# A change to a kernel

A Trainium2 kernel in raw Bass for eight cores. Each change is traced through the code before it is run; then its result is given, and at the end why.

## The inputs

From the reference program:

~~~python
kernel_name = 'mk_prb_d1_jaxref_1024_4d715f'
def setup_inputs(seed: int = 0):
    np.random.seed(seed)
    _w = jnp.asarray
    def _L0_attn_setup():
        import jax, jax.numpy as jnp
        import numpy as np
        NUM_HEADS = 16
        EPS = 1e-05
        key = jax.random.key(seed)
        ks = jax.random.split(key, 9)
        B, S, D = (2, 2048, 1024)
        s = 1.0 / np.sqrt(D)
        return {'x': jax.random.normal(ks[0], (B, S, D), dtype=jnp.float32), 'Wq': jax.random.uniform(ks[1], (D, D), jnp.float32, -s, s), 'bq': jax.random.uniform(ks[2], (D,), jnp.float32, -s, s), 'Wk': jax.random.uniform(ks[3], (D, D), jnp.float32, -s, s), 'bk': jax.random.uniform(ks[4], (D,), jnp.float32, -s, s), 'Wv': jax.random.uniform(ks[5], (D, D), jnp.float32, -s, s), 'bv': jax.random.uniform(ks[6], (D,), jnp.float32, -s, s), 'Wo': jax.random.uniform(ks[7], (D, D), jnp.float32, -s, s), 'bo': jax.random.uniform(ks[8], (D,), jnp.float32, -s, s)}
    _L0_attn_in = _L0_attn_setup()
    def _L0_ffn_setup():
        import jax, jax.numpy as jnp
        import numpy as np
        LN_EPS = 1e-12
        key = jax.random.key(seed)
        ks = jax.random.split(key, 8)
        B, S, H, I, E = (4, 2048, 1024, 4096, 8)
        sH = 1.0 / np.sqrt(H)
        sI = 1.0 / np.sqrt(I)
        return {'hidden_states': jax.random.normal(ks[0], (B, S, H), dtype=jnp.float32), 'Wr': jax.random.uniform(ks[1], (E, H), jnp.float32, -sH, sH), 'W1': jax.random.uniform(ks[2], (E, H, I), jnp.float32, -sH, sH), 'b1': jax.random.uniform(ks[3], (E, I), jnp.float32, -sH, sH), 'Wo': jax.random.uniform(ks[4], (I, H), jnp.float32, -sI, sI), 'bo': jax.random.uniform(ks[5], (H,), jnp.float32, -sI, sI), 'gamma': jnp.ones((H,), jnp.float32), 'beta': jnp.zeros((H,), jnp.float32)}
    _L0_ffn_in = _L0_ffn_setup()
    _d = {
        "L0_attn_x": _L0_attn_in["x"],
        "L0_attn_Wq": _L0_attn_in["Wq"],
        "L0_attn_bq": _L0_attn_in["bq"],
        "L0_attn_Wk": _L0_attn_in["Wk"],
        "L0_attn_bk": _L0_attn_in["bk"],
        "L0_attn_Wv": _L0_attn_in["Wv"],
        "L0_attn_bv": _L0_attn_in["bv"],
        "L0_attn_Wo": _L0_attn_in["Wo"],
        "L0_attn_bo": _L0_attn_in["bo"],
        "L0_ffn_Wr": _L0_ffn_in["Wr"],
        "L0_ffn_W1": _L0_ffn_in["W1"],
        "L0_ffn_b1": _L0_ffn_in["b1"],
        "L0_ffn_Wo": _L0_ffn_in["Wo"],
        "L0_ffn_bo": _L0_ffn_in["bo"],
        "L0_ffn_gamma": _L0_ffn_in["gamma"],
        "L0_ffn_beta": _L0_ffn_in["beta"],
    }
    _x0 = _d["L0_attn_x"]
    _d["L0_attn_x"] = jax.random.normal(jax.random.fold_in(jax.random.key(seed), 1), (4, 4096, 1024), dtype=_x0.dtype)
    del _x0
    return _d
~~~

## The kernel

This version passes the check below. Parts that the changes do not touch are left out, as marked.

~~~python
import numpy as np
import ml_dtypes
from contextlib import ExitStack
import concourse.bass as bass
import concourse.mybir as mybir
from concourse.bass_utils import run_bass_kernel_spmd
F32 = mybir.dt.float32
BF16 = mybir.dt.bfloat16
I32 = mybir.dt.int32
AF = mybir.ActivationFunctionType
ALU = mybir.AluOpType
AX = mybir.AxisListType.X
BF = ml_dtypes.bfloat16
D = 1024
S = 4096
T = 2048
NE = 8
NP = 8
CAP = 288
NSLOT = NE * CAP
NBLK = NSLOT // 128
NPASS = 8
XR = 864
HR = 768
EPS1 = 1e-5
EPS3 = 1e-12
def groups_first():
    out = []
    for k in range(4):
        out.append([("Q", k), ("K", k), ("K", 4 + k), ("V", k), ("NQ", k), ("NK", k),
                    ("V", 4 + k), ("NK", 4 + k)])
    return out
def groups_fill(g):
    out = [("Q", i) for i in range(4)] + [("K", i) for i in range(8)]
    out += [("V", 0)] + [("NQ", i) for i in range(4)] + [("V", 1), ("V", 2)]
    out += [("NK", i) for i in range(4)] + [("V", 3), ("V", 4)]
    out += [("NK", i) for i in range(4, 8)] + [("V", 5), ("V", 6), ("V", 7)]
    if g == 1:
        out.append(("RT", 0))
    return out
def n_units(kind):
    return 8 if kind in ("Q", "K", "V") else 1
def base_of(g):
    return 32 * g + (1 if g >= 2 else 0)
def index_of(g):
    seq = [x for blk in groups_first() for x in blk] if g == 0 else groups_fill(g)
    return {key: base_of(g) + i for i, key in enumerate(seq)}
def fill_plan(g):
    seq = groups_fill(g + 1)
    units = [(key, u) for key in seq for u in range(n_units(key[0]))]
    weight = [6.0 if n % 32 == 0 else 1.0 for n in range(128)]
    total = sum(weight[:126])
    plan, at, acc = [], 0, 0.0
    for n in range(128):
        acc += weight[n] if n < 126 else 0.0
        upto = min(len(units), int(round(acc / total * len(units))))
        plan.append(units[at:upto])
        at = upto
    assert at == len(units)
    return plan
def build():
    nc = bass.Bass("TRN2", target_bir_lowering=False)
    x_h = nc.dram_tensor("xseq", [S, D], F32, kind="ExternalInput").ap()
    wq_h = nc.dram_tensor("wq_c", [NP, 128, 1024], F32, kind="ExternalInput").ap()
    wk_h = nc.dram_tensor("wk_c", [NP, 128, 1024], F32, kind="ExternalInput").ap()
    wv_h = nc.dram_tensor("wv_c", [NP, 128, 1024], F32, kind="ExternalInput").ap()
    wo_h = nc.dram_tensor("wo_c", [128, 8 * 1024], F32, kind="ExternalInput").ap()
    wrt_h = nc.dram_tensor("wrt_c", [128, 64], F32, kind="ExternalInput").ap()
    w1_h = nc.dram_tensor("w1_c", [NE * 16, 128, 2048], F32, kind="ExternalInput").ap()
    wo2_h = nc.dram_tensor("wo2_c", [128, 32 * 1024], F32, kind="ExternalInput").ap()
    bq_h = nc.dram_tensor("bq_t", [128, 8], F32, kind="ExternalInput").ap()
    bk_h = nc.dram_tensor("bk_t", [128, 8], F32, kind="ExternalInput").ap()
    bv_h = nc.dram_tensor("bv_t", [128, 8], F32, kind="ExternalInput").ap()
    b1_h = nc.dram_tensor("b1_t", [128, 32 * 8], F32, kind="ExternalInput").ap()
    bo_h = nc.dram_tensor("bo_b", [128, D], F32, kind="ExternalInput").ap()
    bo2_h = nc.dram_tensor("bo2_b", [128, D], F32, kind="ExternalInput").ap()
    ga_h = nc.dram_tensor("ga_b", [128, D], F32, kind="ExternalInput").ap()
    be_h = nc.dram_tensor("be_b", [128, D], F32, kind="ExternalInput").ap()
    y_h = nc.dram_tensor("y", [T, D], F32, kind="ExternalOutput").ap()
    xn_scr = nc.dram_tensor("xn_scr", [T, D], BF16, kind="Internal").ap()
    xb_scr = nc.dram_tensor("xb_scr", [T, D], F32, kind="Internal").ap()
    res_scr = nc.dram_tensor("res_scr", [T, D], F32, kind="Internal").ap()
    w1bf = nc.dram_tensor("w1bf", [NE * 16, 128, 2048], BF16, kind="Internal").ap()
    perm_g = nc.dram_tensor("perm_g", [NPASS * NSLOT, 1], I32, kind="Internal").ap()
    perm_s = nc.dram_tensor("perm_s", [NPASS * NSLOT, 1], I32, kind="Internal").ap()
# ... lines 86 to 99 left out
    tok_c = nc.inline_tensor((np.arange(16)[None, :] * 128 + np.arange(128)[:, None])
                             .astype(np.int32), name="tok_c").ap()
    ctx = ExitStack()
    with ctx:
        E = ctx.enter_context
        def sb(stack, name, cols, dt):
            return stack.enter_context(nc.sbuf_tensor(name, [128, cols], dt))
# ... lines 107 to 121 left out
        ntb = sb(ctx, "ntb", 1, F32)
        mx = sb(ctx, "mx", 12, F32)
        mq = sb(ctx, "mq", 1, F32)
        mk = sb(ctx, "mk", 1, F32)
        msw = sb(ctx, "msw", 1, F32)
        msi = sb(ctx, "msi", 1, I32)
        negm = [sb(ctx, f"negm{j}", 1, F32) for j in range(2)]
        desti = sb(ctx, "desti", 16, I32)
        tokid = sb(ctx, "tokid", 16, I32)
        npi = sb(ctx, "npi", 1, I32)
        idxg = sb(ctx, "idxg", NBLK, I32)
        idxs = sb(ctx, "idxs", NBLK, I32)
        bos = sb(ctx, "bos", D, F32)
        st_x = ExitStack()
        xnT = sb(st_x, "xnT", 8 * S, BF16)
        st_x.close()
        wo2 = sb(ctx, "wo2", 32 * 1024, BF16)
        st_a = ExitStack()
        O_u = sb(st_a, "O_u", 16 * 1024, BF16)
        wo = sb(st_a, "wo", 8 * 1024, BF16)
        st_a.close()
        st_a = ExitStack()
        xbt = [sb(st_a, f"xbt{j}", D, F32) for j in range(2)]
        bo2s = sb(st_a, "bo2s", D, F32)
        xtf = [sb(st_a, f"xtf{j}", D, F32) for j in range(2)]
        st_a.close()
        st_a = ExitStack()
        xeT = sb(st_a, "xeT", 7168, BF16)
        xe = [sb(st_a, f"xe{j}", D, BF16) for j in range(4)]
# ... lines 151 to 153 left out
        bes = sb(st_a, "bes", D, F32)
        st_a.close()
        E(nc.sbuf_tensor("ow_region", [128, 24 * 1024], BF16))
        st_w = ExitStack()
        stA = sb(st_w, "stA", 512, F32)
        stB = sb(st_w, "stB", 512, F32)
        sums = sb(st_w, "sums", 512, F32)
# ... lines 161 to 178 left out
        fills = sb(st_w, "fills", 144, I32)
        st_w.close()
        w1r = [sb(ctx, f"w1r{j}", 2048, BF16) for j in range(4)]
        st_b = ExitStack()
        KT = [None, None]
        QT = [None, None]
        V = [None, None]
        KT[0] = sb(st_b, "KT0", S, BF16)
        QT[0] = sb(st_b, "QT0", T, BF16)
        V[0] = sb(st_b, "V0", 32 * 192, BF16)
        wqkv = [sb(st_b, f"wqkv{j}", 3072, BF16) for j in range(2)]
        sqq = sb(st_b, "sqq", 2048, BF16)
        st_c = ExitStack()
        KT[1] = sb(st_c, "KT1", S, BF16)
        QT[1] = sb(st_c, "QT1", T, BF16)
        V[1] = sb(st_c, "V1", 32 * 192, BF16)
        P = [sb(st_c, f"P{j}", 1024, BF16) for j in range(4)]
        st_c.close()
        st_c = ExitStack()
        xnf = [sb(st_c, f"xnf{j}", D, F32) for j in range(2)]
        xnb = [sb(st_c, f"xnb{j}", D, BF16) for j in range(2)]
        xt = [sb(st_c, f"xt{j}", D, F32) for j in range(4)]
        st_c.close()
        st_b.close()
        st_b = ExitStack()
        hT = sb(st_b, "hT", 32 * HR, BF16)
        rt = [sb(st_b, f"rt{j}", D, F32) for j in range(4)]
        xr = [sb(st_b, f"xr{j}", D, F32) for j in range(2)]
        st_b.close()
        def ps(stack, name, cols, dt):
            return stack.enter_context(nc.psum_tensor(name, [128, cols], dt))
        pa = ExitStack()
        sc = [ps(pa, f"sc{j}", 1024, F32) for j in range(2)]
        acc = [ps(pa, f"acc{j}", 512, F32) for j in range(2)]
        fb = [ps(pa, f"fb{j}", 512, F32) for j in range(2)]
        pa.close()
        pa = ExitStack()
        tp1 = [ps(pa, f"tp1_{j}", 1024, F32) for j in range(2)]
        pb = ps(pa, "pb", 1024, BF16)
        lgp = ps(pa, "lgp", 512, F32)
        pa.close()
        pa = ExitStack()
        yp = [ps(pa, f"yp{j}", 1024, F32) for j in range(2)]
        zp = [ps(pa, f"zp{j}", 512, F32) for j in range(2)]
        xp = [ps(pa, f"xp{j}", 1024, BF16) for j in range(2)]
        pa.close()
        def sem(name):
            return E(nc.semaphore(name))
        s_cst = sem("s_cst")
        s_bos = sem("s_bos")
        s_ms = sem("s_ms")
        s_xl = [sem(f"s_xl{j}") for j in range(4)]
# ... lines 231 to 236 left out
        s_xp = sem("s_xp")
        s_rt = sem("s_rt")
        s_xb = sem("s_xb")
        s_xns = [sem(f"s_xns{j}") for j in range(2)]
        s_xbs = [sem(f"s_xbs{j}") for j in range(2)]
        s_w = [sem(f"s_w{j}") for j in range(2)]
        s_F = sem("s_F")
        s_E = sem("s_E")
        s_sqr = sem("s_sqr")
        s_ng = sem("s_ng")
        s_S = sem("s_S")
        s_P = sem("s_P")
        s_VA = sem("s_VA")
        s_V = sem("s_V")
        s_cp = sem("s_cp")
        s_O = sem("s_O")
        s_d = sem("s_d")
        s_lg = sem("s_lg")
        s_oh = sem("s_oh")
        s_dst = sem("s_dst")
        s_fl = sem("s_fl")
        s_prm = sem("s_prm")
        s_wo = sem("s_wo")
        s_w1c = [sem(f"s_w1c{j}") for j in range(4)]
        s_wo2 = sem("s_wo2")
# ... lines 262 to 290 left out
        idx = [index_of(g) for g in range(NP)]
        plans = [fill_plan(g) for g in range(NP - 1)]
        n_groups = base_of(NP)
        pos_last = {g: max(idx[g].values()) for g in range(NP)}
        def tok_col(j):
            return j
# ... lines 297 to 304 left out
        def squares_upto(g, key):
            kind, i = key
            if g == 0:
                return 3 * (i % 4) + (1 if kind == "NQ" else 2 if i < 4 else 3)
            return 12 + 3 * (g - 1) + (1 if kind == "NQ" else 2 if i < 4 else 3)
        def square_slot(g, key):
            kind, i = key
            if g == 0:
                return 0 if kind == "NQ" else 1 if i < 4 else 2
            return i % 4
        def blocks_of_step(e):
            lo = (CAP * (e - 1)) // 128 if e >= 1 else 0
            return list(range(lo, CAP * e // 128)) if e >= 1 else []
        def loads_of_step(e):
            if e + 1 >= NE:
                return []
            lo = -(-CAP * (e + 1) // 128)
            return list(range(lo, -(-CAP * (e + 2) // 128)))
        in_order = [("T", b) for b in range(3)]
        for e in range(NE + 1):
            outs = [(b, oc) for b in blocks_of_step(e) for oc in range(32)]
            for ic in range(32):
                if ic % 8 == 4 and ic // 8 >= 1 and ic // 8 - 1 < len(loads_of_step(e)):
                    in_order.append(("T", loads_of_step(e)[ic // 8 - 1]))
                in_order += [("Y", b) for b, oc in outs[ic * len(outs) // 32:(ic + 1) * len(outs) // 32]
                             if oc == 31]
        block = E(nc.Block())
        def sp_ffn_lists(sy, p):
            lo = p * NSLOT
            with nc.allow_non_contiguous_dma(reason="slot lists"):
                sy.dma_start(out=idxg[:, :], in_=perm_g[bass.ds(lo, NSLOT), :].rearrange(
                    "(b p) o -> p (b o)", p=128)).then_inc(f_ix, 16)
                sy.dma_start(out=idxs[:, :], in_=perm_s[bass.ds(lo, NSLOT), :].rearrange(
                    "(b p) o -> p (b o)", p=128)).then_inc(f_ix, 16)
        def sp_ffn_weights(sy):
            for k in range(NE * 16):
                if k >= 4:
                    sy.wait_ge(f_Z, 2 * (k - 4) + 2)
                sy.dma_start(out=w1r[k % 4][:, :], in_=w1bf[k]).then_inc(f_w[k % 4], 16)
        def meet(eng):
            eng.sem_inc(b_in, 1)
            eng.wait_ge(b_go, 1)
            eng.sem_inc(b_out, 1)
        @block.sync
        def _(sy):
            for i in range(32):
                row = (i // 2) * 128 + (T if i % 2 else 0)
                if i >= 4:
                    sy.wait_ge(s_nm, i - 3)
                sy.dma_start(out=xt[i % 4][:, :], in_=x_h[row:row + 128, :]).then_inc(s_xl[i % 4], 16)
            sy.wait_ge(s_prm, 16 * 32)
            sp_ffn_lists(sy, 0)
            sy.wait_ge(s_V, 1024)
            for tt in range(2):
                sy.dma_start(out=xr[tt][:, :], in_=x_h[tt * 128:(tt + 1) * 128, :]).then_inc(s_xr[tt], 16)
            sy.wait_ge(s_O, 32)
            for j in range(4):
                sy.wait_ge(s_w1c[j], 16 * 32)
            for k in range(4):
                sy.dma_start(out=w1r[k][:, :], in_=w1bf[k]).then_inc(f_w[k], 16)
            for tt in range(2, 16):
                sy.wait_ge(s_ox, tt - 1)
                sy.dma_start(out=xr[tt % 2][:, :],
                             in_=x_h[tt * 128:(tt + 1) * 128, :]).then_inc(s_xr[tt % 2], 16)
            sy.wait_ge(s_op, 16)
            sy.dma_start(out=gas[:, :], in_=ga_h[:, :]).then_inc(s_gb, 16)
            sy.dma_start(out=bes[:, :], in_=be_h[:, :]).then_inc(s_gb, 16)
            for k in range(4, NE * 16):
                sy.wait_ge(f_Z, 2 * (k - 4) + 2)
                sy.dma_start(out=w1r[k % 4][:, :], in_=w1bf[k]).then_inc(f_w[k % 4], 16)
            sy.wait_ge(s_dst, 1)
            n = sy.value_load(npi[0:1, 0:1])
            with sy.If(n > 1):
                with sy.Fori(1, n) as p:
                    meet(sy)
                    sp_ffn_lists(sy, p)
                    sp_ffn_weights(sy)
        def gp_gather_xe(ge, b):
            if b >= 4:
                ge.wait_ge(f_T, b - 3)
            ge.indirect_dma_start(
                out=xe[b % 4][:, :], out_offset=None, in_=xn_scr[:, :],
                in_offset=bass.IndirectOffsetOnAxis(idxg[:, b:b + 1], 0)).then_inc(f_g[b % 4], 16)
        def gp_gather_rows(ge, b):
            if b >= 2:
                ge.wait_ge(f_sc[b % 2], 16 * (b // 2))
            ge.indirect_dma_start(
                out=xb[b % 2][:, :], out_offset=None, in_=xb_scr[:, :],
                in_offset=bass.IndirectOffsetOnAxis(idxg[:, b:b + 1], 0)).then_inc(f_xb[b % 2], 16)
            ge.indirect_dma_start(
                out=rb[b % 2][:, :], out_offset=None, in_=res_scr[:, :],
                in_offset=bass.IndirectOffsetOnAxis(idxg[:, b:b + 1], 0)).then_inc(f_rb[b % 2], 16)
        def gp_beta(ge, b):
            ge.wait_ge(f_rb[b % 2], 16 * (b // 2 + 1))
            ge.tensor_tensor(out=rb[b % 2][:, :], in0=rb[b % 2][:, :], in1=bes[:, :],
                             op=ALU.add).then_inc(f_be, 1)
        def gp_scatter(ge, b):
            ge.wait_ge(f_o, b + 1)
            ge.indirect_dma_start(
                out=y_h[:, :], out_offset=bass.IndirectOffsetOnAxis(idxs[:, b:b + 1], 0),
                in_=xb[b % 2][:, :], in_offset=None,
                bounds_check=T - 1, oob_is_err=False).then_inc(f_sc[b % 2], 16)
        def gp_ffn(ge, first):
            nxt = 4
            for b in range(NBLK):
# ... lines 410 to 433 left out
        def _(ge):
            def load_w(g):
                ge.dma_start(out=wqkv[g % 2][:, 0:1024], in_=wq_h[g]).then_inc(s_w[g % 2], 16)
                ge.dma_start(out=wqkv[g % 2][:, 1024:2048], in_=wk_h[g]).then_inc(s_w[g % 2], 16)
                ge.dma_start(out=wqkv[g % 2][:, 2048:3072], in_=wv_h[g]).then_inc(s_w[g % 2], 16)
            load_w(0)
            ge.memset(V[0][:, :].rearrange("p (c s) -> p c s", s=192)[:, :, 64:128], 1.0).then_inc(s_ms, 1)
# ... lines 441 to 461 left out
            def cast_w1(k):
                if k >= 4:
                    ge.wait_ge(s_w1c[k % 4], 16 * (k // 4))
                ge.dma_start(out=w1bf[k], in_=w1_h[k]).then_inc(s_w1c[k % 4], 16)
            done = 0
            for g in range(NP):
                if g + 2 < NP:
                    ge.wait_ge(s_F, pos_last[g] + 1)
                    load_w(g + 2)
                for c in range(16):
                    if c % 4 == 0:
                        ge.wait_ge(s_P, 128 * g + 8 * c + 1)
                    cast_w1(done)
                    done += 1
# ... lines 476 to 483 left out
                if g == 2:
# ... lines 485 to 487 left out
                    ge.dma_start(out=wo[:, :], in_=wo_h[:, :]).then_inc(s_wo, 16)
            ge.wait_ge(s_F, n_groups)
            for c in range(8):
                ge.dma_start(out=wo2[:, c * 4096:(c + 1) * 4096],
# ... lines 492 to 523 left out
        def te_block_in(te, b):
            te.wait_ge(f_g[b % 4], 16 * (b // 4 + 1))
            if b >= 2:
                te.wait_ge(f_X, b - 1)
            for kc in range(8):
                ins = te.transpose(xp[b % 2][:, kc * 128:(kc + 1) * 128],
                                   xe[b % 4][:, kc * 128:(kc + 1) * 128], idb[:, :])
            ins.then_inc(f_T, 1)
        def te_hidden(te, e, ic):
            z = e * 32 + ic
# ... lines 534 to 541 left out
            for kc in range(8):
                ins = te.matmul(zp[z % 2][:, 0:CAP],
                                w1r[k % 4][:, kc * 256 + (ic % 2) * 128:kc * 256 + (ic % 2 + 1) * 128],
                                xeT[:, kc * XR + lo:kc * XR + lo + CAP],
                                start=(kc == 0), stop=(kc == 7))
            ins.then_inc(f_Z, 1)
        def te_out(te, b, ic):
            if ic == 0:
                te.wait_ge(f_G, 32 * (-(-128 * (b + 1) // CAP)))
                if b >= 2:
                    te.wait_ge(f_Ye, b - 1)
            lo = ic * HR + (b * 128) % HR
            for hb in range(2):
                ins = te.matmul(yp[b % 2][:, hb * 512:(hb + 1) * 512], hT[:, lo:lo + 128],
                                wo2[:, ic * 1024 + hb * 512:ic * 1024 + (hb + 1) * 512],
                                start=(ic == 0), stop=(ic == 31))
            if ic == 31:
                ins.then_inc(f_Y, 1)
        def te_ffn(te):
            for e in range(NE):
# ... lines 562 to 573 left out
        def _(te):
            def unit(g, key, u):
                kind, i = key
                f = idx[g][key]
                bank = fb[f % 2]
                w = wqkv[g % 2]
                if u == 0 and f >= 2:
                    te.wait_ge(s_E, f - 1)
                if kind in ("Q", "K"):
                    off = 0 if kind == "Q" else 1024
                    ins = te.matmul(bank[:, :], w[:, off + u * 128:off + (u + 1) * 128],
                                    xnT[:, u * S + i * 512:u * S + (i + 1) * 512],
                                    start=(u == 0), stop=(u == 7))
                elif kind == "V":
                    j = u // 2
                    for kc in range((u % 2) * 4, (u % 2) * 4 + 4):
                        tok = (4 * i + j) * 128
                        ins = te.matmul(bank[:, j * 128:(j + 1) * 128],
                                        xnT[:, kc * S + tok:kc * S + tok + 128],
                                        w[:, 2048 + kc * 128:2048 + (kc + 1) * 128],
                                        start=(kc == 0), stop=(kc == 7))
                elif kind == "RT":
                    te.wait_ge(s_oh, 1)
                    te.matmul(bank[:, 0:128], up[:, :], oh[:, :], start=True, stop=True)
                    ins = te.matmul(bank[:, 128:256], ones[:, :], oh[:, :], start=True, stop=True)
                else:
                    te.wait_ge(s_sqr, squares_upto(g, key))
                    sl = square_slot(g, key)
                    ins = te.matmul(bank[:, :], bones[:, :], sqq[:, sl * 512:(sl + 1) * 512],
                                    start=True, stop=True)
                if u == n_units(kind) - 1:
                    ins.then_inc(s_F, 1)
            te.wait_ge(s_cst, 16 * 15)
            first = groups_first()
            for i in range(36):
                a = i - 1
                if 0 <= a < 32:
# ... lines 611 to 618 left out
                    else:
                        if t >= 1:
                            te.wait_ge(s_xp, t)
                        for kc in range(8):
                            ins = te.transpose(pb[:, kc * 128:(kc + 1) * 128],
                                               xnb[t % 2][:, kc * 128:(kc + 1) * 128], idb[:, :])
                    ins.then_inc(s_tr, 1)
                r = i - 3
                if 0 <= r < 32 and r % 2 == 0:
                    t = r // 2
                    te.wait_ge(s_xf, t + 1)
                    for kc in range(8):
                        ins = te.matmul(lgp[:, t * 8:(t + 1) * 8],
                                        xtf[t % 2][:, kc * 128:(kc + 1) * 128],
                                        wrt[:, kc * 8:(kc + 1) * 8], start=(kc == 0), stop=(kc == 7))
                    ins.then_inc(s_rt, 1)
                if i >= 10:
                    k = (i - 10) // 8
                    if k < 3:
                        todo = first[k][(i - 10) % 8:(i - 10) % 8 + 1]
                        at_first = (i - 10) % 8 == 0
                    else:
                        todo = first[3] if i == 35 else []
                        at_first = i == 35
                    if at_first:
                        te.wait_ge(s_w[0], 48)
                        te.wait_ge(s_xo, 4 * k + 4)
                        te.wait_ge(s_xp, 4 * k + 4)
                    for key in todo:
                        for u in range(n_units(key[0])):
                            unit(0, key, u)
            seen = [0]
            def copied(f):
                if f + 1 > seen[0]:
                    te.wait_ge(s_E, f + 1)
                    seen[0] = f + 1
            def scores(n):
                g, r = divmod(n, 128)
                qt, c = divmod(r, 32)
                copied(idx[g][("Q", qt)])
                copied(idx[g][("K", c // 4)])
                if n >= 2:
                    te.wait_ge(s_P, n - 1)
                for h in range(2):
                    ins = te.matmul(sc[n % 2][:, h * 512:(h + 1) * 512],
                                    KT[g % 2][h * 64:(h + 1) * 64, c * 128:(c + 1) * 128],
                                    QT[g % 2][h * 64:(h + 1) * 64, qt * 512:(qt + 1) * 512],
                                    start=True, stop=True)
                ins.then_inc(s_S, 1)
            te.wait_ge(s_xf, 16)
            te.wait_ge(s_ms, 4)
            scores(0)
            scores(1)
            for n in range(1024):
                g, r = divmod(n, 128)
                c = r % 32
                q = n // 32
                plan = plans[g][r] if g < NP - 1 else []
                early, late = (plan[:4], plan[4:]) if c == 0 else ([], plan)
                if r == 0 and g < NP - 1:
                    te.wait_ge(s_w[(g + 1) % 2], 48 * ((g + 1) // 2 + 1))
                te.wait_ge(s_P, n + 1)
                if n + 2 < 1024:
                    scores(n + 2)
                for key, u in early:
                    unit(g + 1, key, u)
                copied(idx[g][("V", c // 4)])
                if n == 0:
                    te.wait_ge(s_lg, 1)
                if c == 0 and q >= 1:
                    te.wait_ge(s_cp, 2 * q - 1)
                ins = te.matmul(acc[0][:, :], V[g % 2][:, c * 192:c * 192 + 128], P[n % 4][:, 0:512],
                                start=(c == 0), stop=(c == 31))
                if c == 31:
                    ins.then_inc(s_VA, 1)
                if c == 0:
                    for key, u in late[:2]:
                        unit(g + 1, key, u)
                    late = late[2:]
                    if q >= 1:
                        te.wait_ge(s_cp, 2 * q)
                te.matmul(acc[1][:, :], V[g % 2][:, c * 192 + 64:c * 192 + 192], P[n % 4][:, 512:1024],
                          start=(c == 0), stop=(c == 31)).then_inc(s_V, 1)
                for key, u in late:
                    unit(g + 1, key, u)
            te.wait_ge(s_wo, 16)
            te.wait_ge(s_E, n_groups)
            te.wait_ge(s_cp, 64)
            for tt in range(16):
                te.wait_ge(s_O, 29 + tt // 4)
                if tt >= 2:
                    te.wait_ge(s_ob, tt - 1)
                else:
                    te.wait_ge(s_P, 1024)
                for g in range(8):
                    for hb in range(2):
                        ins = te.matmul(yp[tt % 2][:, hb * 512:(hb + 1) * 512],
                                        O_u[:, tt * 1024 + g * 128:tt * 1024 + (g + 1) * 128],
                                        wo[:, g * 1024 + hb * 512:g * 1024 + (hb + 1) * 512],
                                        start=(g == 0), stop=(g == 7))
                ins.then_inc(s_op, 1)
                if tt >= 13:
                    te_block_in(te, tt - 13)
# ... lines 722 to 731 left out
        def se_block_in(se, b):
            se.wait_ge(f_T, b + 1)
            view = xeT[:, 0:8 * XR].rearrange("p (k r) -> p k r", r=XR)
            src = xp[b % 2][:, :].rearrange("p (k r) -> p k r", r=128)
            lo = (b * 128) % XR
            n = min(128, XR - lo)
            if n < 128:
                se.activation(out=view[:, :, 0:128 - n], in_=src[:, :, n:128], func=AF.Copy)
            se.activation(out=view[:, :, lo:lo + n], in_=src[:, :, 0:n], func=AF.Copy).then_inc(f_X, 1)
        def se_gelu(se, e, ic):
            z = e * 32 + ic
            se.wait_ge(f_Z, z + 1)
            lo = (e * CAP) % HR
            n = min(CAP, HR - lo)
            bias = b1s[:, ic * 8 + e:ic * 8 + e + 1]
            if n < CAP:
                se.activation(out=hT[:, ic * HR:ic * HR + CAP - n], in_=zp[z % 2][:, n:CAP],
                              func=AF.Gelu, bias=bias)
            se.activation(out=hT[:, ic * HR + lo:ic * HR + lo + n], in_=zp[z % 2][:, 0:n],
                          func=AF.Gelu, bias=bias).then_inc(f_G, 1)
        def se_ffn(se):
            for e in range(NE):
                ins_b = loads_of_step(e)
                for ic in range(32):
                    se_gelu(se, e, ic)
                    if ic % 8 == 4 and ic // 8 >= 1 and ic // 8 - 1 < len(ins_b):
                        se_block_in(se, ins_b[ic // 8 - 1])
        @block.scalar
        def _(se):
            for dst, src in [(idf, idf_c), (idb, idb_c), (bones, bon_c), (wrt, wrt_h), (b1s, b1_h),
                             (bqs, bq_h), (bks, bk_h), (bvs, bv_h), (bo2s, bo2_h), (up, up_c),
                             (ones, one_c), (w8, w8_c), (ecol, ecol_c), (smask, smask_c),
                             (tokid, tok_c)]:
                se.dma_start(out=dst[:, :], in_=src[:, :]).then_inc(s_cst, 16)
            se.dma_start(out=bos[:, :], in_=bo_h[:, :]).then_inc(s_bos, 16)
            xview = xnT[:, :].rearrange("p (k r) -> p k r", r=S)
            for i in range(35):
                if i < 32:
                    se.wait_ge(s_st, i + 1)
                    if i >= 2:
                        se.wait_ge(s_nm, i - 1)
                    se.activation(out=sd[i % 2][:, :], in_=mv[i % 2][:, 1:2], func=AF.Sqrt,
                                  bias=epsA[:, :]).then_inc(s_sq, 1)
                a = i - 2
                if 0 <= a < 32 and a % 2 == 1:
                    t = a // 2
                    se.wait_ge(s_tr, a + 1)
                    se.activation(out=xview[:, :, T + t * 128:T + (t + 1) * 128],
                                  in_=pb[:, :].rearrange("p (k r) -> p k r", r=128),
                                  func=AF.Copy).then_inc(s_xp, 1)
                a = i - 3
                if 0 <= a < 32 and a % 2 == 0:
                    t = a // 2
                    se.wait_ge(s_xf, t + 1)
                    se.activation(out=xview[:, :, t * 128:(t + 1) * 128],
                                  in_=xtf[t % 2][:, :].rearrange("p (k r) -> p k r", r=128),
                                  func=AF.Copy).then_inc(s_xo, 1)
            se.wait_ge(s_nm, 32)
            for n in range(1024):
                g = n // 128
                if n % 128 == 0:
                    se.wait_ge(s_ng, g + 1)
                if n >= 4:
                    se.wait_ge(s_V, n - 3)
                se.wait_ge(s_S, n + 1)
                se.activation(out=P[n % 4][:, :], in_=sc[n % 2][:, :], func=AF.Exp,
                              bias=negm[g % 2][:, :], scale=0.125).then_inc(s_P, 1)
            def o_apply(tt):
                se.wait_ge(s_or, tt + 1)
                se.activation(out=rt[tt % 4][:, :], in_=rt[tt % 4][:, :], func=AF.Identity,
                              bias=nmr[tt % 2][:, :], scale=rs[tt % 2][:, :]).then_inc(s_oa, 1)
            for tt in range(16):
                se.wait_ge(s_ob, tt + 1)
                se.activation(out=rt[tt % 4][:, :], in_=rt[tt % 4][:, :], func=AF.Relu).then_inc(s_rl, 1)
                if tt >= 1:
                    o_apply(tt - 1)
                se.wait_ge(s_os, tt + 1)
                se.activation(out=sd[tt % 2][:, :], in_=mv[tt % 2][:, 1:2], func=AF.Sqrt,
                              bias=epsA[:, :]).then_inc(s_osq, 1)
                if tt >= 13:
# ... lines 812 to 848 left out
        def _(ve):
            chain = [0]
            def link(ins):
                ins.then_inc(s_d, 1)
                chain[0] += 1
                ve.wait_ge(s_d, chain[0])
            def copy_out(g, key):
                kind, i = key
                f = idx[g][key]
                bank = fb[f % 2]
                ve.wait_ge(s_F, f + 1)
                if kind == "Q":
                    ve.tensor_scalar(out=QT[g % 2][:, i * 512:(i + 1) * 512], in0=bank[:, :],
# ... lines 862 to 872 left out
                else:
                    col = i if kind == "NQ" else 4 + i
                    ve.reduce_max(out=mx[:, col:col + 1], in_=bank[:, :], axis=AX).then_inc(s_E, 1)
            def square(src, lo, hi, slot):
                ve.tensor_tensor(out=sqq[:, slot * 512:slot * 512 + hi - lo], in0=src[:, lo:hi],
                                 in1=src[:, lo:hi], op=ALU.mult).then_inc(s_sqr, 1)
            def bound(g):
                f = max(idx[g][("NK", 7)], idx[g][("NQ", 3)])
                ve.wait_ge(s_E, f + 1)
                ve.reduce_max(out=mq[:, :], in_=mx[:, 0:4], axis=AX)
                link(ve.reduce_max(out=mk[:, :], in_=mx[:, 4:12], axis=AX))
                link(ve.tensor_tensor(out=mq[:, :], in0=mq[:, :], in1=mk[:, :], op=ALU.mult))
                ve.tensor_copy(out=msw[0:64, :], in_=mq[64:128, :])
                link(ve.tensor_copy(out=msw[64:128, :], in_=mq[0:64, :]))
                link(ve.tensor_tensor(out=mq[:, :], in0=mq[:, :], in1=msw[:, :], op=ALU.max))
                link(ve.tensor_scalar(out=msi[:, :], in0=mq[:, :].bitcast(I32), scalar1=0.5,
                                      scalar2=532487669.0, op0=ALU.mult, op1=ALU.add))
                if g >= 2:
                    ve.wait_ge(s_P, 128 * (g - 1))
                ve.tensor_scalar(out=negm[g % 2][:, :], in0=msi[:, :].bitcast(F32), scalar1=-0.13125,
                                 scalar2=None, op0=ALU.mult).then_inc(s_ng, 1)
# ... lines 894 to 896 left out
            def prologue(key):
                kind, i = key
                copy_out(0, key)
                f = idx[0][key]
                if kind in ("Q", "K"):
                    ve.wait_ge(s_E, f + 1)
                    slot = 0 if kind == "Q" else 1 if i < 4 else 2
                    square(QT[0] if kind == "Q" else KT[0], i * 512, (i + 1) * 512, slot)
# ... lines 905 to 942 left out
            ve.wait_ge(s_rt, 16)
            ve.tensor_copy(out=lg[:, :], in_=lgp[:, 0:128]).then_inc(s_lg, 1)
            for key in first[3]:
                prologue(key)
                if key == ("NK", 7):
                    bound(0)
            def choose():
                v3 = lg[:, :].rearrange("p (t e) -> p t e", e=8)
                e3 = eq[:, :].rearrange("p (t e) -> p t e", e=8)
                ve.wait_ge(s_lg, 1)
                link(ve.tensor_reduce(out=lm[:, :], in_=v3, axis=AX, op=ALU.max))
                link(ve.tensor_tensor(out=e3, in0=v3, in1=lm[:, :].unsqueeze(2).to_broadcast([128, 16, 8]),
# ... lines 955 to 961 left out
            def slots():
                f = idx[1][("RT", 0)]
                ve.wait_ge(s_E, f + 1)
                ve.wait_ge(s_oh, 1)
                r3 = rk[:, :].rearrange("p (e t) -> p e t", t=16)
                rv = rk[:, :].rearrange("p (e t) -> p t e", t=16)
                link(ve.tensor_tensor_scan(out=cum[:, :], data0=smask[:, :], data1=pc[:, 128:256],
                                           initial=0.0, op0=ALU.mult, op1=ALU.add))
                link(ve.tensor_tensor(out=rk[:, :], in0=cum[:, :], in1=pc[:, 128:256], op=ALU.subtract))
                link(ve.tensor_tensor(out=rk[:, :], in0=rk[:, :], in1=pc[:, 0:128], op=ALU.add))
                link(ve.tensor_tensor(out=rk[:, :], in0=rk[:, :], in1=oh[:, :], op=ALU.mult))
                link(ve.tensor_reduce(out=rsel[:, :], in_=rv, axis=AX, op=ALU.add))
                o3 = oh[:, :].rearrange("p (e t) -> p e t", t=16)
                link(ve.tensor_tensor(out=r3, in0=o3, in1=ecol[:, :].unsqueeze(2).to_broadcast([128, 8, 16]),
                                      op=ALU.mult))
                link(ve.tensor_reduce(out=dsel[:, :], in_=rv, axis=AX, op=ALU.add))
                link(ve.tensor_tensor(out=dsel[:, :], in0=dsel[:, :], in1=rsel[:, :], op=ALU.add))
                for k in range(1, NPASS):
                    link(ve.tensor_scalar(out=lm[:, :], in0=rsel[:, :], scalar1=float(CAP * k),
                                          scalar2=float(NSLOT - CAP), op0=ALU.is_gt, op1=ALU.mult))
                    link(ve.tensor_tensor(out=dsel[:, :], in0=dsel[:, :], in1=lm[:, :], op=ALU.add))
                link(ve.reduce_max(out=cmx[:, :],
                                   in_=cum[:, :].rearrange("p (e t) -> p e t", t=16)[:, :, 15], axis=AX))
                link(ve.memset(cnp[:, :], 1.0))
                for k in range(1, NPASS):
                    link(ve.scalar_tensor_tensor(out=cnp[:, :], in0=cmx[:, :], scalar=float(CAP * k),
                                                 in1=cnp[:, :], op0=ALU.is_gt, op1=ALU.add))
                link(ve.tensor_copy(out=npi[:, :], in_=cnp[:, :]))
                ve.tensor_copy(out=desti[:, :], in_=dsel[:, :]).then_inc(s_dst, 1)
            def drain(q):
                ve.wait_ge(s_VA, q + 1)
                if q >= 1:
                    ve.wait_ge(s_O, q)
                ve.tensor_copy(out=stA[:, :], in_=acc[0][:, :]).then_inc(s_cp, 1)
                ve.wait_ge(s_V, 32 * (q + 1))
                ve.tensor_copy(out=stB[:, :], in_=acc[1][:, :]).then_inc(s_cp, 1)
            def divide(q, step):
                g, qt = divmod(q, 4)
                if step == 0:
                    ve.wait_ge(s_cp, 2 * q + 2)
                    ve.tensor_copy(out=sums[0:64, :], in_=stA[64:128, :])
                    link(ve.tensor_copy(out=sums[64:128, :], in_=stB[0:64, :]))
                elif step <= 4:
                    lo = (step - 1) * 128
                    link(ve.reciprocal(out=rec[:, lo:lo + 128], in_=sums[:, lo:lo + 128]))
                elif step == 5:
                    ve.tensor_tensor(out=stA[0:64, :], in0=stA[0:64, :], in1=rec[0:64, :], op=ALU.mult)
                    link(ve.tensor_tensor(out=stB[64:128, :], in0=stB[64:128, :], in1=rec[64:128, :],
                                          op=ALU.mult))
                else:
                    view = O_u[:, :].rearrange("p (t g c) -> p t g c", g=8, c=128)
                    ve.tensor_scalar(out=view[0:64, 4 * qt:4 * qt + 4, g, :],
                                     in0=stA[0:64, :].rearrange("p (t c) -> p t c", c=128),
                                     scalar1=bvs[0:64, g:g + 1], scalar2=None, op0=ALU.add)
                    ve.tensor_scalar(out=view[64:128, 4 * qt:4 * qt + 4, g, :],
                                     in0=stB[64:128, :].rearrange("p (t c) -> p t c", c=128),
                                     scalar1=bvs[64:128, g:g + 1], scalar2=None,
                                     op0=ALU.add).then_inc(s_O, 1)
            steps_at = {2: 0, 5: 1, 8: 2, 11: 3, 14: 4, 17: 5, 19: 6}
            for j in range(2):
                ve.wait_ge(s_xns[j], 16 * 8)
                ve.wait_ge(s_xbs[j], 16 * 8)
            ve.wait_ge(s_tr, 32)
            ve.wait_ge(s_xo, 16)
            ve.wait_ge(s_xb, 16)
            choose()
            for n in range(1024):
                g, r = divmod(n, 128)
                c = r % 32
                q = n // 32
                if c == 31:
                    drain(q)
                if q >= 1 and c in steps_at:
                    divide(q - 1, steps_at[c])
                if g < NP - 1:
                    for key in done_at[g].get(r, []):
                        copy_out(g + 1, key)
                        f = idx[g + 1][key]
                        if key == ("K", 7):
                            ve.wait_ge(s_E, f + 1)
                            square(QT[(g + 1) % 2], 0, 2048, 0)
                        if key == ("NQ", 3):
                            square(KT[(g + 1) % 2], 0, 2048, 0)
                        if key == ("NK", 3):
                            square(KT[(g + 1) % 2], 2048, 4096, 0)
                        if key == ("NK", 7):
                            bound(g + 1)
                        if key == ("RT", 0):
                            slots()
            for step in range(7):
                divide(31, step)
            ve.wait_ge(s_bos, 16)
            ve.wait_ge(s_V, 1024)
            def o_scale(tt):
                ve.wait_ge(s_osq, tt + 1)
                link(ve.reciprocal(out=rs[tt % 2][:, :], in_=sd[tt % 2][:, :]))
                ve.scalar_tensor_tensor(out=nmr[tt % 2][:, :], in0=mv[tt % 2][:, 0:1], scalar=-1.0,
                                        in1=rs[tt % 2][:, :], op0=ALU.mult, op1=ALU.mult).then_inc(s_or, 1)
            for tt in range(16):
                ve.wait_ge(s_op, tt + 1)
                if tt >= 4:
                    ve.wait_ge(s_rs[tt % 4], 16 * (tt // 4))
                ve.tensor_tensor(out=rt[tt % 4][:, :], in0=yp[tt % 2][:, :], in1=bos[:, :],
                                 op=ALU.add).then_inc(s_ob, 1)
                if tt >= 1:
# ... lines 1067 to 1080 left out
            with ve.If(n > 1):
                with ve.Fori(1, n) as _p:
# ... lines 1083 to 1085 left out
                    ve_ffn(ve, link)
    return nc
_NC_CACHE = {}
def _get_nc():
    if "nc" not in _NC_CACHE:
        _NC_CACHE["nc"] = build()
    return _NC_CACHE["nc"]
def kernel(L0_attn_x, L0_attn_Wq, L0_attn_bq, L0_attn_Wk, L0_attn_bk,
# ... lines 1094 to 1105 left out
    def qkv_lay(W):
        return np.ascontiguousarray(
            W.reshape(8, 128, 8, 128).transpose(2, 1, 0, 3).reshape(8, 128, 1024))
    def per_partition(b):
        return np.ascontiguousarray(f(b, dtype=np.float32).reshape(8, 128).T)
    def rows(b):
        return np.ascontiguousarray(np.broadcast_to(f(b, dtype=np.float32).reshape(1, D), (128, D)))
    wo_c = np.ascontiguousarray(
# ... lines 1114 to 1146 left out
~~~

## The check

Each version is built for the chip and then run in the instruction-level simulator with its race detector on. The run must end, and the outputs must be finite and agree with the reference within bounds. A version can fail by a data race, a semaphore race, a deadlock, NaN or inf, wrong values, a read of memory that it has not written, or a refusal by the build. The simulator fills memory that was never written with NaN and refuses most reads of bytes that still belong to an earlier tile.

## Change 1, to the kernel above

~~~diff
--- before.py
+++ after.py
@@ -48,12 +48,9 @@
 def fill_plan(g):
     seq = groups_fill(g + 1)
     units = [(key, u) for key in seq for u in range(n_units(key[0]))]
-    weight = [6.0 if n % 32 == 0 else 1.0 for n in range(128)]
-    total = sum(weight[:126])
-    plan, at, acc = [], 0, 0.0
+    plan, at = [], 0
     for n in range(128):
-        acc += weight[n] if n < 126 else 0.0
-        upto = min(len(units), int(round(acc / total * len(units))))
+        upto = (n // 4 + 1) * len(units) // 32 if n % 4 == 0 else at
         plan.append(units[at:upto])
         at = upto
     assert at == len(units)
@@ -131,7 +128,6 @@
         npi = sb(ctx, "npi", 1, I32)
         idxg = sb(ctx, "idxg", NBLK, I32)
         idxs = sb(ctx, "idxs", NBLK, I32)
-        bos = sb(ctx, "bos", D, F32)
         st_x = ExitStack()
         xnT = sb(st_x, "xnT", 8 * S, BF16)
         st_x.close()
@@ -192,13 +188,17 @@
         KT[1] = sb(st_c, "KT1", S, BF16)
         QT[1] = sb(st_c, "QT1", T, BF16)
         V[1] = sb(st_c, "V1", 32 * 192, BF16)
-        P = [sb(st_c, f"P{j}", 1024, BF16) for j in range(4)]
+        P = [sb(st_c, f"P{j}", 1024, BF16) for j in range(6)]
         st_c.close()
         st_c = ExitStack()
         xnf = [sb(st_c, f"xnf{j}", D, F32) for j in range(2)]
         xnb = [sb(st_c, f"xnb{j}", D, BF16) for j in range(2)]
         xt = [sb(st_c, f"xt{j}", D, F32) for j in range(4)]
         st_c.close()
+        st_b.close()
+        st_b = ExitStack()
+        sb(st_b, "upto_sqq", 18 * 1024, BF16)
+        bos = sb(st_b, "bos", D, F32)
         st_b.close()
         st_b = ExitStack()
         hT = sb(st_b, "hT", 32 * HR, BF16)
@@ -246,7 +246,7 @@
         s_ng = sem("s_ng")
         s_S = sem("s_S")
         s_P = sem("s_P")
-        s_VA = sem("s_VA")
+        s_X = sem("s_X")
         s_V = sem("s_V")
         s_cp = sem("s_cp")
         s_O = sem("s_O")
@@ -354,7 +354,10 @@
                 sy.dma_start(out=xt[i % 4][:, :], in_=x_h[row:row + 128, :]).then_inc(s_xl[i % 4], 16)
             sy.wait_ge(s_prm, 16 * 32)
             sp_ffn_lists(sy, 0)
-            sy.wait_ge(s_V, 1024)
+            sy.wait_ge(s_F, n_groups)
+            sy.wait_ge(s_sqr, 12 + 3 * (NP - 1))
+            sy.dma_start(out=bos[:, :], in_=bo_h[:, :]).then_inc(s_bos, 16)
+            sy.wait_ge(s_V, 512)
             for tt in range(2):
                 sy.dma_start(out=xr[tt][:, :], in_=x_h[tt * 128:(tt + 1) * 128, :]).then_inc(s_xr[tt], 16)
             sy.wait_ge(s_O, 32)
@@ -665,42 +668,53 @@
                                     QT[g % 2][h * 64:(h + 1) * 64, qt * 512:(qt + 1) * 512],
                                     start=True, stop=True)
                 ins.then_inc(s_S, 1)
+            def values(n, rows, h):
+                c = n % 32
+                lo = rows * 64
+                first = rows == 0 if h == x else rows == 1
+                return te.matmul(acc[h][:, :],
+                                 V[(n // 128) % 2][lo:lo + 64, c * 192 + h * 64:c * 192 + h * 64 + 128],
+                                 P[n % 6][lo:lo + 64, h * 512:(h + 1) * 512],
+                                 start=(c == 0 and first), stop=(c == 31 and not first))
             te.wait_ge(s_xf, 16)
             te.wait_ge(s_ms, 4)
             scores(0)
             scores(1)
-            for n in range(1024):
+            for p in range(513):
+                n = 2 * p
+                a = n - 2
                 g, r = divmod(n, 128)
-                c = r % 32
-                q = n // 32
-                plan = plans[g][r] if g < NP - 1 else []
-                early, late = (plan[:4], plan[4:]) if c == 0 else ([], plan)
-                if r == 0 and g < NP - 1:
-                    te.wait_ge(s_w[(g + 1) % 2], 48 * ((g + 1) // 2 + 1))
-                te.wait_ge(s_P, n + 1)
+                x = (p + 1) % 2
+                if n < 1024:
+                    te.wait_ge(s_P, n + 1)
                 if n + 2 < 1024:
                     scores(n + 2)
-                for key, u in early:
-                    unit(g + 1, key, u)
-                copied(idx[g][("V", c // 4)])
-                if n == 0:
-                    te.wait_ge(s_lg, 1)
-                if c == 0 and q >= 1:
-                    te.wait_ge(s_cp, 2 * q - 1)
-                ins = te.matmul(acc[0][:, :], V[g % 2][:, c * 192:c * 192 + 128], P[n % 4][:, 0:512],
-                                start=(c == 0), stop=(c == 31))
-                if c == 31:
-                    ins.then_inc(s_VA, 1)
-                if c == 0:
-                    for key, u in late[:2]:
+                if a >= 0:
+                    if n == 1024:
+                        te.wait_ge(s_P, 1024)
+                    copied(idx[a // 128][("V", (a % 32) // 4)])
+                    if a == 0:
+                        te.wait_ge(s_lg, 1)
+                    if a % 32 == 0 and a > 0:
+                        te.wait_ge(s_cp, 2 * (a // 32))
+                    values(a, 0, x)
+                    values(a, 1, 1 - x)
+                    values(a + 1, 0, x)
+                    values(a + 1, 1, 1 - x).then_inc(s_X, 1)
+                if n + 3 < 1024:
+                    te.wait_ge(s_P, n + 2)
+                    scores(n + 3)
+                if a >= 0:
+                    te.wait_ge(s_X, p)
+                    values(a, 0, 1 - x)
+                    values(a, 1, x)
+                    values(a + 1, 0, 1 - x)
+                    values(a + 1, 1, x).then_inc(s_V, 1)
+                if g < NP - 1:
+                    if r == 0:
+                        te.wait_ge(s_w[(g + 1) % 2], 48 * ((g + 1) // 2 + 1))
+                    for key, u in plans[g][r]:
                         unit(g + 1, key, u)
-                    late = late[2:]
-                    if q >= 1:
-                        te.wait_ge(s_cp, 2 * q)
-                te.matmul(acc[1][:, :], V[g % 2][:, c * 192 + 64:c * 192 + 192], P[n % 4][:, 512:1024],
-                          start=(c == 0), stop=(c == 31)).then_inc(s_V, 1)
-                for key, u in late:
-                    unit(g + 1, key, u)
             te.wait_ge(s_wo, 16)
             te.wait_ge(s_E, n_groups)
             te.wait_ge(s_cp, 64)
@@ -763,7 +777,6 @@
                              (ones, one_c), (w8, w8_c), (ecol, ecol_c), (smask, smask_c),
                              (tokid, tok_c)]:
                 se.dma_start(out=dst[:, :], in_=src[:, :]).then_inc(s_cst, 16)
-            se.dma_start(out=bos[:, :], in_=bo_h[:, :]).then_inc(s_bos, 16)
             xview = xnT[:, :].rearrange("p (k r) -> p k r", r=S)
             for i in range(35):
                 if i < 32:
@@ -791,10 +804,10 @@
                 g = n // 128
                 if n % 128 == 0:
                     se.wait_ge(s_ng, g + 1)
-                if n >= 4:
-                    se.wait_ge(s_V, n - 3)
+                if n >= 6 and n % 2 == 0:
+                    se.wait_ge(s_V, n // 2 - 2)
                 se.wait_ge(s_S, n + 1)
-                se.activation(out=P[n % 4][:, :], in_=sc[n % 2][:, :], func=AF.Exp,
+                se.activation(out=P[n % 6][:, :], in_=sc[n % 2][:, :], func=AF.Exp,
                               bias=negm[g % 2][:, :], scale=0.125).then_inc(s_P, 1)
             def o_apply(tt):
                 se.wait_ge(s_or, tt + 1)
@@ -989,11 +1002,10 @@
                 link(ve.tensor_copy(out=npi[:, :], in_=cnp[:, :]))
                 ve.tensor_copy(out=desti[:, :], in_=dsel[:, :]).then_inc(s_dst, 1)
             def drain(q):
-                ve.wait_ge(s_VA, q + 1)
+                ve.wait_ge(s_V, 16 * (q + 1))
                 if q >= 1:
                     ve.wait_ge(s_O, q)
                 ve.tensor_copy(out=stA[:, :], in_=acc[0][:, :]).then_inc(s_cp, 1)
-                ve.wait_ge(s_V, 32 * (q + 1))
                 ve.tensor_copy(out=stB[:, :], in_=acc[1][:, :]).then_inc(s_cp, 1)
             def divide(q, step):
                 g, qt = divmod(q, 4)
@@ -1029,8 +1041,8 @@
                 g, r = divmod(n, 128)
                 c = r % 32
                 q = n // 32
-                if c == 31:
-                    drain(q)
+                if c == 0 and q >= 1:
+                    drain(q - 1)
                 if q >= 1 and c in steps_at:
                     divide(q - 1, steps_at[c])
                 if g < NP - 1:
@@ -1048,10 +1060,11 @@
                             bound(g + 1)
                         if key == ("RT", 0):
                             slots()
+            drain(31)
             for step in range(7):
                 divide(31, step)
             ve.wait_ge(s_bos, 16)
-            ve.wait_ge(s_V, 1024)
+            ve.wait_ge(s_V, 512)
             def o_scale(tt):
                 ve.wait_ge(s_osq, tt + 1)
                 link(ve.reciprocal(out=rs[tt % 2][:, :], in_=sd[tt % 2][:, :]))
~~~

### Trace

1. Hunks in order.
 - `fill_plan`: units are now placed only at n % 4 == 0.
 - `bos`: moves from the long-lived SBUF list into the `st_b` region, behind a 36 KiB placeholder `upto_sqq`.
 - `P`: 4 buffers become 6.
 - Semaphores: `s_VA` goes and `s_X` comes.
 - SP: loads `bos` after `s_F` and `s_sqr` waits, and the `s_V` total becomes 512.
 - TensorE: the main loop runs in pairs of chunks, with `values` on 64-row halves into `acc[0]` and `acc[1]`.
 - ScalarE: loses the `bos` load, uses P % 6 and a new `s_V` wait.
 - VectorE: `drain` waits on `s_V` only, runs at c == 0 of the next block, plus `drain(31)` at the end.

2. Fill plan. At n = 0, upto = len // 32; at n = 124, upto = 32·len // 32 = len, so the assert holds. Group 1 has 173 units, the others 172, about five or six per slot. TensorE visits r = 0, 2, …, 126, which covers every multiple of 4, so no unit is skipped. The table `done_at` lies in lines left out; only its use is visible.

3. SBUF. In bytes per partition `st_b` holds KT0 8192, QT0 4096, V0 12288, wqkv 12288, sqq 4096: 40960. The first `st_c` adds 8192 + 4096 + 12288 + 12288 = 36864, for 77824. The old peak there was 73728, and hT + rt + xr is 49152 + 16384 + 8192 = 73728. The region grows by 4096 while `bos` leaves 4096 below it, so the top does not move.

4. What does `bos` lie on? The placeholder is 18·1024·2 = 36864 bytes, exactly KT0 + QT0 + V0 + wqkv. Hence `bos` covers `sqq` at 36864..40960 and also a part of hT (0..49152).
 - Against `sqq`: SP waits `s_F` ≥ n_groups = base_of(8) = 257, the sum of 32 + 33 + 6·32, so every norm matmul that reads sqq is complete. `s_sqr` ≥ 12 + 21 = 33 covers the last square, since squares_upto for NK 4–7 of group 7 is 12 + 18 + 3 = 33.
 - Against hT: ScalarE writes hT in `se_gelu`. Its own loop waits `s_ob` up to 16 first, and `s_ob` is incremented by the very instruction that reads `bos`. The last read precedes the first hT write.
 - The reader waits `s_bos` 16, and the SP load increments it by 16.

5. Other aliases. xr lies at 65536..73728 of the region, over P[0]..P[3]. SP loads it after `s_V` ≥ 512, when all values matmuls are finished. rt lies over QT1 and V1, and VectorE writes it after `s_V` 512 as well. P[4] and P[5] lie above xr.

6. Score coverage. Scores 0 and 1 come first; trip p issues 2p+2 and 2p+3. At p = 510 these are 1022 and 1023; at p = 511 both guards stop. scores(n+2) waits `s_P` ≥ n+1, so exp n has read that sc slot; scores(n+3) waits n+2. At p = 512, n = 1024, g = 8, neither scores nor units run and the wait is `s_P` 1024. Values for a and a+1 need `s_P` ≥ n; they have n+1.

7. P reuse. Exp n overwrites the slot of n−6. Chunk n−6 is consumed at p = (n−6)/2 + 1 = n/2 − 2, and `se.wait_ge(s_V, n // 2 - 2)` asks exactly that. Chunk 6 waits for 1, chunk 8 for 2. The odd one shares its pair's trip. `s_V` sits on the last of eight matmuls; the Trainium skill's TensorE page says MATMULs complete in program order, so one increment covers both row halves.

8. Is there a cycle between exp and values? At p = 1, TensorE needs `s_P` 3 and then 4; exps 2 and 3 have no `s_V` wait. `s_V` becomes 1 and exp 6 is released. In general trip p needs exp 2p+1, which needs `s_V` ≥ p − 2, given by trip p−2.

9. Row tiles into one bank. The Trainium skill's PSUM page says writes from different row tiles into one bank collide unless software separates them. p = 1 has x = 0: the first half sends rows 0 to acc[0] and rows 1 to acc[1]; the second half swaps. Between them `te.wait_ge(s_X, p)` holds until the first half's last matmul completes, and `s_X` rises once per trip, so p is the right count. Does trip 2 collide with the end of trip 1? p = 2 has x = 1: rows 0 to acc[1], rows 1 to acc[0], the same pairing as trip 1's second half. Each bank stays with one row tile across that edge. Scores pair h = 0 with the first bank and h = 1 with the second on every trip.

10. Start and stop flags. c = 0 occurs at p = 1, 17, …, with x = 0: `first` is true for (rows 0, h 0) and (rows 1, h 1), the first-half calls. Each bank gets one start, and the second half adds. c = 31 occurs at p = 16 with x = 1: the second-half calls (rows 0, h 0) and (rows 1, h 1) are not first, so they stop. The two groups lie in separate banks, so neither start clears the other's written bits. V and P slices both start at partition 0 or 64, as the row tile needs; the output spans 128 partitions and 512 columns.

11. Drain. Block q ends at p = 16(q+1), and `drain(q)` waits `s_V` 16(q+1). TensorE's next start, a = 32k, waits `s_cp` 2k, that is both copies. No VectorE read meets a write of acc. lgp lies in acc[1]'s bank; `s_lg` is awaited at a = 0, before either accumulator.

12. Could the drain at c == 0 deadlock with the fills? At n = 32q VectorE waits for TensorE's trip 16q before that trip's units. Earlier units wait `s_E` f − 1, met by copies VectorE makes at earlier n, provided `done_at` names the unit's own slot or one shortly after. Within one slot, NQ 2 may need the NQ 0 copy; VectorE does that after the drain, and the drain depends only on matmuls ahead of those units. `divide(q-1)` still runs at c 2..19, after `drain(q-1)`, and its `s_O` precedes the next drain. `drain(31)` comes before `divide(31, …)`. A large lag in the unseen `done_at` would matter, but nothing printed shows one.

13. Reuse of KT, QT and V. Units for group g+1 begin at the end of trip 64g, after the last values of group g−1 (a+1 = 128g − 1). Copies wait `s_F` of later matmuls on the same in-order stream. `bound(g+1)` still waits `s_P` 128g.

14. Leftover names. No printed line still uses `s_VA` or `s_V` 1024. The GpSimd waits in lines left out cannot be checked.

15. Weighing. The riskiest new access is the swapped row half writing a bank that the other row tile has just written; `te.wait_ge(s_X, p)` and the alternating x close it. Next is `bos` over sqq and hT, closed by `s_F` 257, `s_sqr` 33 and ScalarE's `s_ob` wait. Counts match at the first, middle and last trips. The forecast is that the version passes, with the residue in unseen lines.

Verdict before the run: it passes the check (chance of passing: 85 in 100).

### Result

The version passed the check. It also gave the right result on a Trainium2 chip.

## Why change 1 passed

A near version failed with a data race:

~~~text
PsumBankConflict: PSUM bank conflict (core 0): PE WRITE(acc1) and the earlier PE WRITE(acc1) both use PSUM bank 5, partitions 0-31, and nothing orders them: the earlier instruction is PE instruction #754 and engine PE is only synchronized with PE instructions through #750. PSUM collision: two Tensor Engine matmuls from different row tiles (stationary operands at SBUF partitions 64 and 0, tiling mode 64x128) write the same PSUM bank quadrant (partitions 0-127 and 0-127) without ordering. The PE array runs different row tiles of one tiling mode concurrently; on trn2 this is NRT error 1004 (PSUM_COLLISION) at 4 or more fp32 columns per matmul and silently wrong sums at 1-2 columns.
[cut]
~~~

From that version to this one (the hunks that bear on the fault; 10 others are left out):

~~~diff
--- before.py
+++ after.py
@@ -244,4 +247,5 @@
         s_S = sem("s_S")
         s_P = sem("s_P")
+        s_X = sem("s_X")
         s_V = sem("s_V")
         s_cp = sem("s_cp")
@@ -662,37 +669,51 @@
                                     start=True, stop=True)
                 ins.then_inc(s_S, 1)
+            def values(n, rows, h):
+                c = n % 32
+                lo = rows * 64
+                first = rows == 0 if h == x else rows == 1
+                return te.matmul(acc[h][:, :],
+                                 V[(n // 128) % 2][lo:lo + 64, c * 192 + h * 64:c * 192 + h * 64 + 128],
+                                 P[n % 6][lo:lo + 64, h * 512:(h + 1) * 512],
+                                 start=(c == 0 and first), stop=(c == 31 and not first))
             te.wait_ge(s_xf, 16)
             te.wait_ge(s_ms, 4)
             scores(0)
             scores(1)
-            def values(n, rows, h):
-                c = n % 32
-                lo = rows * 64
-                return te.matmul(acc[h][:, :],
-                                 V[(n // 128) % 2][lo:lo + 64, c * 192 + h * 64:c * 192 + h * 64 + 128],
-                                 P[n % 4][lo:lo + 64, h * 512:(h + 1) * 512],
-                                 start=(c == 0 and rows == h), stop=(c == 31 and rows == h))
-            for n in range(1024):
+            for p in range(513):
+                n = 2 * p
+                a = n - 2
                 g, r = divmod(n, 128)
-                c = r % 32
-                q = n // 32
-                plan = plans[g][r] if g < NP - 1 else []
-                if r == 0 and g < NP - 1:
-                    te.wait_ge(s_w[(g + 1) % 2], 48 * ((g + 1) // 2 + 1))
-                te.wait_ge(s_P, n + 1)
-                copied(idx[g][("V", c // 4)])
-                if n == 0:
-                    te.wait_ge(s_lg, 1)
-                if c == 0 and q >= 1:
-                    te.wait_ge(s_cp, 2 * q)
-                x = n % 2
-                values(n, 0, x)
-                values(n, 1, 1 - x)
+                x = (p + 1) % 2
+                if n < 1024:
+                    te.wait_ge(s_P, n + 1)
                 if n + 2 < 1024:
                     scores(n + 2)
-                values(n, 0, 1 - x)
-                values(n, 1, x).then_inc(s_V, 1)
-                for key, u in plan:
-                    unit(g + 1, key, u)
+                if a >= 0:
+                    if n == 1024:
+                        te.wait_ge(s_P, 1024)
+                    copied(idx[a // 128][("V", (a % 32) // 4)])
+                    if a == 0:
+                        te.wait_ge(s_lg, 1)
+                    if a % 32 == 0 and a > 0:
+                        te.wait_ge(s_cp, 2 * (a // 32))
+                    values(a, 0, x)
+                    values(a, 1, 1 - x)
+                    values(a + 1, 0, x)
+                    values(a + 1, 1, 1 - x).then_inc(s_X, 1)
+                if n + 3 < 1024:
+                    te.wait_ge(s_P, n + 2)
+                    scores(n + 3)
+                if a >= 0:
+                    te.wait_ge(s_X, p)
+                    values(a, 0, 1 - x)
+                    values(a, 1, x)
+                    values(a + 1, 0, 1 - x)
+                    values(a + 1, 1, x).then_inc(s_V, 1)
+                if g < NP - 1:
+                    if r == 0:
+                        te.wait_ge(s_w[(g + 1) % 2], 48 * ((g + 1) // 2 + 1))
+                    for key, u in plans[g][r]:
+                        unit(g + 1, key, u)
             te.wait_ge(s_wo, 16)
             te.wait_ge(s_E, n_groups)
~~~

The risk sits in `values`: each accumulator bank is written from both row halves. Row tiles at partitions 0 and 64 write one PSUM bank. The Trainium skill's PSUM page and the message both say that different row tiles may not write a bank at the same time unless software separates them. Queue order alone does not.

Here the first half of a trip writes rows 0 to `acc[x]` and rows 1 to `acc[1 - x]`. Its last matmul carries `.then_inc(s_X, 1)`, and `te.wait_ge(s_X, p)` stands before the swapped half. At the trip edge `x = (p + 1) % 2` repeats the pairing just used, so each bank keeps its row tile.

The near version issues `values(n, 1, 1 - x)`, then `scores(n + 2)`, then `values(n, 0, 1 - x)`, with no completion wait on the first half. The `s_P` wait inside `scores` concerns ScalarE's exp. The message names two `acc1` writes in bank 5 with stationary operands at partitions 64 and 0. Likely this is that pair at n = 0, where x = 0 sends both to `acc[1]`; the message does not name the iteration. The near version on a chip: not run.

The trace in hindsight. The forecast was right. Step 9 decided it: both the `s_X` wait and the alternating x are needed, and it checked each. Steps 10 and 11 rightly closed the flags and the drain.

Two small slips: step 6 says values "have n+1". At p = 512 the wait is `te.wait_ge(s_P, 1024)`, which is n, and n suffices. Step 1 says that `drain` "waits on `s_V` only"; that leaves out its `ve.wait_ge(s_O, q)` for q >= 1, which the change keeps and step 12 uses.

Steps 2 and 12 left `done_at` open and step 14 the unprinted GpSimd waits. The simulator pass shows no hang or race there in the simulator; the right result on the chip covers that run.

To carry over. When a contraction is split into row tiles of one tiling mode that swap accumulator banks, check that a completion wait or an explicit drain separates every change of row tile in a bank, at the swap and at the trip edge.
